# A change to a kernel

A Trainium2 kernel in raw Bass. Each change is traced through the code before it is run; then its result is given, and at the end why.

## The inputs

From the reference program:

~~~python
kernel_name = 'mk_gnn_preln_d4_gnn_r64_31b297'
~~~

The reference program's inputs, by name, type and shape:

~~~text
x: float32 [50000, 128]
src: int32 [12500]
dst: int32 [12500]
edge_type_100: int32 [12500]
L0_gnn_Ws: float32 [3, 128, 128]
L0_gnn_att_src: float32 [3, 128]
L0_gnn_att_dst: float32 [3, 128]
L0_gnn_bias: float32 [3, 128]
L1_gnn_basis_weights: float32 [4, 128, 128]
L1_gnn_coefficients: float32 [100, 4]
L1_gnn_loop_weight: float32 [128, 128]
L2_gnn_W_src: float32 [128, 128]
L2_gnn_attn_src: float32 [8, 16]
L2_gnn_attn_dst: float32 [8, 16]
L2_gnn_bias: float32 [128]
L3_gnn_W_neigh: float32 [128, 128]
L3_gnn_b_neigh: float32 [128]
L3_gnn_W_edge: float32 [128, 256]
L3_gnn_b_edge: float32 [128]
L3_gnn_W_lin: float32 [128, 256]
L3_gnn_b_lin: float32 [128]
~~~

## The kernel

This version passes the check below. Parts that the changes do not touch are left out, as marked.

~~~python
import concourse.bass as bass
from concourse import mybir
from contextlib import ExitStack, contextmanager
from itertools import count
F32 = mybir.dt.float32
I32 = mybir.dt.int32
U8 = mybir.dt.uint8
ALU = mybir.AluOpType
ACT = mybir.ActivationFunctionType
AX = mybir.AxisListType
N = 50000
C = 128
E = 12500
P = 128
BIG = 1.0e30
LN_EPS = 1e-5
# ... lines 17 to 21 left out
class Phase(ExitStack):
    def __init__(self, nc):
        super().__init__()
        self.nc, self.semaphores = nc, []
    def semaphore(self, name):
        self.semaphores.append(self.nc.alloc_semaphore(name))
        return self.semaphores[-1]
# ... lines 29 to 36 left out
class Affine:
    def __init__(self, register, a, b, first=1):
        self.register, self.a, self.b, self.first = register, a, b, first
# ... lines 40 to 63 left out
def stream(eng, *steps):
    deepest = max(lag for _, lag in steps)
    assert deepest <= GE
    with eng.register(f"stream_round_{next(REGISTERS)}") as own:
        def turn(n, round_=None):
            for step, lag in steps:
                if round_ is not None:
                    step(Affine(round_, GE, n - lag, 2), (n - lag) % GE)
                elif 0 <= n - lag < BLOCKS:
                    step(n - lag, (n - lag) % GE)
# ... lines 74 to 81 left out
T = 100
EP = T * P
J = 4
# ... lines 85 to 87 left out
NODES = 50048
# ... lines 89 to 97 left out
    sb = lambda n, s, d=F32: ctx.enter_context(nc.sbuf_tensor("k_" + n, s, d))
# ... lines 99 to 113 left out
    sb = lambda n, s, d=F32: ctx.enter_context(nc.sbuf_tensor("f_" + n, s, d))
# ... lines 115 to 119 left out
        "found": sb("found", [P, T, WORDS], I32),
# ... lines 121 to 135 left out
def keys(nc, w, k, f, t, ins):
    with phase(nc) as ctx:
        sb = lambda n, s, d=F32: ctx.enter_context(nc.sbuf_tensor("q_" + n, s, d))
        sem = lambda n: ctx.semaphore("q_" + n)
# ... lines 140 to 193 left out
        def _(eng):
# ... lines 195 to 202 left out
            rows = lambda x: x.rearrange("o (t p) -> (o t) p", p=P)
            eng.dma_start(rows(t["dst_row"]), RF[:, 0, :]).then_inc(s_pad, 16)
            eng.dma_start(rows(t["src_row"]), RF[:, 1, :]).then_inc(s_pad, 16)
            eng.dma_start(rows(t["type_row"]), RF[:, 2, :]).then_inc(s_pad, 16)
            eng.dma_start(t["dst_pad"][1:EP + 1, :].rearrange("(t p) o -> t (p o)", p=P), RF[:, 0, :]).then_inc(s_pad, 16)
            with nc.allow_non_contiguous_dma(reason="two words"):
                eng.dma_start(t["dst_pad"][0:EP + 2:EP + 1, :], ENDS[:, :]).then_inc(s_pad, 16)
            eng.wait_ge(s_pad, 80)
            eng.dma_start(PN[:, 0, :], t["dst_pad"][0:EP, :].rearrange("(t p) o -> t (p o)", p=P)).then_inc(s_pn, 16)
            eng.dma_start(PN[:, 1, :], t["dst_pad"][2:EP + 2, :].rearrange("(t p) o -> t (p o)", p=P)).then_inc(s_pn, 16)
# ... lines 213 to 227 left out
        def _(eng):
# ... lines 229 to 240 left out
            for c in range(T):
                eng.indirect_dma_start(out=t["maps"], out_offset=bass.IndirectOffsetOnAxis(ap=M1[:, c:c + 1], axis=0),
                                       in_=ID[:, c:c + 1], in_offset=None, bounds_check=NODES * WORDS - 1, oob_is_err=False).then_inc(s_map1, 16)
# ... lines 244 to 271 left out
        def _(eng):
            n = [0]
            def done(ins_):
                n[0] += 1
                ins_.then_inc(s_v, 1)
# ... lines 277 to 352 left out
            STEPS = 5
            def block_of(b, buf, loads):
# ... lines 355 to 357 left out
                rows = lambda x: x.rearrange("p (j q) -> p j q", j=J)
                v.tensor_tensor(EQ[:, :, :], rows(SB_[:, buf, :]), cols(k["src_col"])[:, :, None].to_broadcast([P, J, P]), ALU.is_equal).then_inc(s_loop, 1)
                v.tensor_scalar(OH[:, 0, :], TB[:, buf, :], RELF[:, 0:1], None, ALU.is_equal).then_inc(s_oh, 1)
                eng.wait_ge(s_loop, b * STEPS + 1)
                v.tensor_tensor(EQ[:, :, :], EQ[:, :, :], UPPER[:, None, :].to_broadcast([P, J, P]), ALU.mult).then_inc(s_loop, 1)
                eng.wait_ge(s_loop, b * STEPS + 2)
                v.tensor_reduce(DUP[:, :], EQ[:, :, :], AX.X, ALU.max).then_inc(s_loop, 1)
                eng.wait_ge(s_loop, b * STEPS + 3)
# ... lines 366 to 369 left out
                eng.wait_ge(s_loop, (b + 1) * STEPS)
# ... lines 371 to 379 left out
def rows_found(nc, k, f):
    with phase(nc) as ctx:
        sb = lambda n, s, d=F32: ctx.enter_context(nc.sbuf_tensor("n_" + n, s, d))
        OWNER, OWN, TMP, TMQ = (sb(n, [P, T]) for n in "owner own tmp tmq".split())
        s_v = ctx.semaphore("n_v")
        block = ctx.enter_context(nc.Block())
        @block.vector
        def _(eng):
            v = nc.vector
            n = [0]
            def done(ins_):
                n[0] += 1
                ins_.then_inc(s_v, 1)
                eng.wait_ge(s_v, n[0])
            done(v.tensor_copy(k["map_ix"][:, :], f["found"][:, :, 0]))
            done(v.tensor_copy(OWNER[:, :], f["found"][:, :, 1]))
            for j in range(1, J):
                done(v.tensor_copy(TMP[:, :], f["found"][:, :, 1 + j]))
# ... lines 398 to 405 left out
UNITS = 98
RING = 14
SHORT = 7
class Ticks:
    def __init__(self, ctx, name, first, units=UNITS):
        self.sem, self.first, self.last = ctx.semaphore(name), first, first + units
# ... lines 412 to 414 left out
class Tick:
    def __init__(self, number_, slot, turn, now=None, following=None):
        self.number, self.slot, self.turn, self.now, self.following = number_, slot, turn, now, following
# ... lines 418 to 442 left out
def local_chain(nc, x, out, w, f, t):
# ... lines 444 to 446 left out
    INVERT = 1
# ... lines 448 to 450 left out
    BACK, LAYER = 7, (None, 11, 15, 19)
    AHEAD = 5
    INVERTS = UNITS + STATS[3]
# ... lines 454 to 458 left out
    with phase(nc) as ctx:
        sb = lambda n, s, d=F32: ctx.enter_context(nc.sbuf_tensor("a_" + n, s, d))
        XA, XB = sb("xa", [P, RING, W]), sb("xb", [P, RING, W])
        NR = [sb(f"nr{k}", [P, 2, W]) for k in range(LNS)]
# ... lines 463 to 471 left out
        s_stats = ticks("stats", 0, INVERTS)
        s_diff, s_square, s_var, s_rstd, s_shift = (ticks(n, INVERT, INVERTS) for n in "diff square var rstd shift".split())
# ... lines 474 to 483 left out
        sem = lambda n: ctx.semaphore("a_" + n)
# ... lines 485 to 494 left out
        def _(eng):
            def load(slot, row):
# ... lines 497 to 505 left out
            def turn(s):
                u = s + AHEAD
                if u < UNITS:
                    if u >= RING:
                        eng.wait_ge(s_state[0].sem, u - RING + BACK + 1)
                    load(u % RING, row_of(u))
                u = s - LAYER[3]
                if u >= 0:
                    eng.wait_ge(s_state[3].sem, s + 1)
                    if u == UNITS - 1:
                        eng.wait_ge(stored[(u - 1) % RING], (UNITS - 2) // RING * 16 + 16)
                    store(u % RING, row_of(u))
# ... lines 518 to 531 left out
            for s in range(UNITS - RING, END):
                turn(s)
# ... lines 534 to 540 left out
        def _(eng):
# ... lines 542 to 548 left out
            def index(T):
                if isinstance(T.turn, int):
                    column = 0
                else:
                    column = (T.turn - 2) * PER
                    eng.wait_ge(s_put[GROUPS - 1], (T.turn - 1) * 32)
# ... lines 555 to 558 left out
            def stats(T, k, rows):
                for j in range(J):
                    last = v.bn_stats(ST[:, T.at(0, 2), k * J + j, :], rows[:, cols(j)])
                return last
            def round_(T, k):
                T.done(eng, s_squashed[k])
                h = HT[0][:, T.at(ROUND[k], SHORT), :]
                v.tensor_tensor(h, PS[ROUND_BANK[k]][:, :], h, ALU.add).then_inc(s_grown[k].sem, 1)
            def body(T):
                z = T.at(0, SHORT)
# ... lines 569 to 571 left out
                if T.holds(NORM[3]):
                    T.done_before(eng, s_shift)
                    T.done_before(eng, s_turned[3])
                    for j in range(1, J):
                        n = 3 * J + j
                        last = v.tensor_scalar(NR[3][:, T.at(NORM[3], 2), cols(j)], normed_rows(T, 3)[:, cols(j)],
                                               RS[:, T.at(1, SHORT), n:n + 1], NM[:, T.at(1, SHORT), n:n + 1], ALU.mult, ALU.add)
                    last.then_inc(s_normed_dve.sem, 1)
                if inverts:
                    before = ST[:, T.at(1, 2), :, :]
                    T.done_before(eng, s_stats)
                    v.tensor_tensor(DF[:, z, :], before[:, :, 1], before[:, :, 4], ALU.subtract)
                    v.tensor_tensor(SM[:, z, :], before[:, :, 1], before[:, :, 4], ALU.add)
                    v.scalar_tensor_tensor(QS[:, z, :], before[:, :, 2], LN_EPS * C, before[:, :, 5], ALU.add, ALU.add).then_inc(s_diff.sem, 1)
                last = None
                if T.holds(STATS[0]):
                    eng.wait_ge(loaded[T.at(0, RING)], T.turn * 16 + 16)
                    last = stats(T, 0, XA[:, T.at(0, RING), :])
# ... lines 590 to 600 left out
                if T.holds(BACK):
                    T.done(eng, s_back)
                    if isinstance(T.turn, int):
# ... lines 604 to 606 left out
                    else:
                        eng.wait_ge(stored[T.at(BACK, RING)], (T.turn - (T.slot < BACK)) * 16)
# ... lines 609 to 611 left out
                if T.holds(LAYER[1]):
                    T.done(eng, s_layer[1])
                    rows = XB[:, T.at(LAYER[1], RING), :]
                    v.scalar_tensor_tensor(rows, PS[LAYER_BANK[1]][:, :], 0.0, rows, ALU.max, ALU.add).then_inc(s_state[1].sem, 1)
                if T.holds(STATS[1]):
                    T.done(eng, s_state[0])
                    last = stats(T, 1, XB[:, T.at(STATS[1], RING), :])
                for k in (2, 3):
                    if T.holds(LAYER[k]):
                        T.done(eng, s_layer[k])
                        rows = XB[:, T.at(LAYER[k], RING), :]
                        v.tensor_tensor(rows, PS[LAYER_BANK[k]][:, :], rows, ALU.add).then_inc(s_state[k].sem, 1)
                    if T.holds(STATS[k]):
                        T.done(eng, s_state[k - 1])
                        last = stats(T, k, XB[:, T.at(STATS[k], RING), :])
                if last is not None:
                    last.then_inc(s_stats.sem, 1)
            run_ticks(eng, body, END)
        @block.gpsimd
        def _(eng):
            for s in (s_rstd, s_shift):
# ... lines 633 to 635 left out
            def own(c):
                if c // J:
                    eng.wait_ge(s_owner[c % J], 16 * (c // J))
                eng.indirect_dma_start(out=t["maps"], out_offset=bass.IndirectOffsetOnAxis(ap=f["own_at"][:, c:c + 1], axis=0),
                                       in_=f["number"][:, c:c + 1], in_offset=None, bounds_check=NODES * WORDS - 1,
                                       oob_is_err=False).then_inc(s_owner[c % J], 16)
            def end_rows(T, n):
                group = n // (2 * WIDE)
                c, side = n // 2, n % 2
                if n == 0:
                    eng.wait_ge(s_index, T.turn - 1)
                if n % (2 * WIDE) == 0:
                    eng.wait_ge(s_put[group], (T.turn - 1) * 32)
                    carry_waits(eng, w)
                eng.indirect_dma_start(out=GX[:, side, c, :], out_offset=None, in_=x,
                                       in_offset=bass.IndirectOffsetOnAxis(ap=GI[:, side, c:c + 1], axis=0),
                                       bounds_check=N - 1, oob_is_err=False).then_inc(s_got[group], 16)
            def body(T):
                z = T.at(0, SHORT)
                if T.holds(INVERT, INVERTS):
# ... lines 656 to 658 left out
                    nc.gpsimd.tensor_tensor(NM[:, z, :], NS[:, z, :], RS[:, z, :], ALU.mult).then_inc(s_shift.sem, 1)
# ... lines 660 to 669 left out
        def _(eng):
            for s in (*s_normed, *s_relu, *s_squashed):
                s.stand(eng)
            def norm(T, k):
                if not T.holds(NORM[k]):
                    return
                T.done_before(eng, s_shift)
                T.done_before(eng, s_turned[k])
                for j in range(J if k < 3 else 1):
                    n = k * J + j
                    last = nc.scalar.activation(NR[k][:, T.at(NORM[k], 2), cols(j)], normed_rows(T, k)[:, cols(j)], ACT.Identity,
                                                bias=NM[:, T.at(1, SHORT), n:n + 1], scale=RS[:, T.at(1, SHORT), n:n + 1])
                last.then_inc(s_normed[k].sem, 1)
            def relu(T, k):
# ... lines 684 to 686 left out
                nc.scalar.activation(HT[k][:, T.at(TURN[k], 2 if k else SHORT), :], PS[TURN_BANK[k]][:, :], ACT.Relu).then_inc(s_relu[k].sem, 1)
# ... lines 688 to 707 left out
        def _(eng):
# ... lines 709 to 724 left out
            def turn(T, k):
                if not T.holds(TURN[k]):
                    return
                T.done_before(eng, s_normed[k])
                if k == 3:
                    T.done_before(eng, s_normed_dve)
                free(T, *USES[k])
                for j in range(J):
                    last = nc.tensor.transpose(PS[TURN_BANK[k]][:, cols(j)], NR[k][:, T.at(TURN[k], 2), cols(j)], w["ident"][:, :])
                last.then_inc(s_turned[k].sem, 1)
            def round_(T, k):
# ... lines 736 to 739 left out
                nc.tensor.matmul(PS[ROUND_BANK[k]][:, :], w["aug0"][:, k, 0:C], HT[0][:, T.at(ROUND[k], SHORT), :],
                                 start=True, stop=True).then_inc(s_product[k].sem, 1)
            def back(T):
# ... lines 743 to 746 left out
                for j in range(J):
                    last = nc.tensor.transpose(PS[BACK_BANK][:, cols(j)], HT[0][:, T.at(BACK, SHORT), cols(j)], w["ident"][:, :])
# ... lines 749 to 760 left out
            def body(T):
                turn(T, 0)
                round_(T, 0)
                turn(T, 1)
# ... lines 765 to 767 left out
                turn(T, 2)
                layer(T, 1, w["loop"][:, :])
                turn(T, 3)
# ... lines 771 to 773 left out
def setup(nc, w, ins):
    with phase(nc) as ctx:
        sb = lambda n, s: ctx.enter_context(nc.sbuf_tensor(n, s, F32))
        sem = lambda n: ctx.semaphore(n)
# ... lines 778 to 819 left out
        def _(eng):
            nc.gpsimd.memset(w["ident"][:, :], 0.0).then_inc(s_pool, 1)
            nc.gpsimd.memset(w["ones"][:, :], 1.0).then_inc(s_pool, 1)
            nc.gpsimd.memset(w["ln_eps"][:, :], LN_EPS).then_inc(s_pool, 1)
# ... lines 824 to 854 left out
def alloc_weights(nc, ctx):
    sb = lambda n, s: ctx.enter_context(nc.sbuf_tensor("w_" + n, s, F32))
    w = {
        "carrier": ctx.enter_context(nc.semaphore("carrier")),
# ... lines 859 to 873 left out
class Norms:
    def __init__(self, nc, ctx, name, w):
        sb = lambda x, s: ctx.enter_context(nc.sbuf_tensor(name + x, s, F32))
        sem = lambda x: ctx.semaphore(name + x)
        self.nc, self.w = nc, w
        self.stats, self.moments = sb("_st", [P, GE, 2 * J, 6]), sb("_mv", [P, GE, 2 * J, 2])
        self.var_eps, self.rstd, self.shift = (sb(n, [P, GE, 2 * J]) for n in ("_ve", "_rs", "_sh"))
        self.s_stats, self.s_moments = sem("_stats"), sem("_moments")
        self.s_var_eps, self.s_rstd, self.s_shift = sem("_var_eps"), sem("_rstd"), sem("_shift")
        self.s_normed = [sem("_normed_src"), sem("_normed_dst")]
    def take(self, eng, rows, b, g):
        for n in range(2 * J):
            self.nc.vector.bn_stats(self.stats[:, g, n, :], rows[:, n // J, n % J, :]).then_inc(self.s_stats, 1)
        wait(eng, self.s_stats, (b + 1) * (2 * J))
        carry_waits(eng, self.w)
        for n in range(2 * J):
            self.nc.vector.bn_aggr(self.moments[:, g, n, :], self.stats[:, g, n, :]).then_inc(self.s_moments, 1)
    def invert(self, eng, b, g):
        wait(eng, self.s_moments, (b + 1) * (2 * J))
        self.nc.gpsimd.tensor_tensor(self.var_eps[:, g, :], self.moments[:, g, :, 1], self.w["ln_eps"][:, :], ALU.add).then_inc(self.s_var_eps, 1)
        wait(eng, self.s_var_eps, b + 1)
        self.nc.gpsimd.tensor_tensor(self.rstd[:, g, :], self.var_eps[:, g, :], self.w["neg_half"][:, :], ALU.pow).then_inc(self.s_rstd, 1)
    def shifts(self, eng, b, g):
        wait(eng, self.s_rstd, b + 1)
        carry_waits(eng, self.w)
        self.nc.vector.scalar_tensor_tensor(self.shift[:, g, :], self.moments[:, g, :, 0], -1.0, self.rstd[:, g, :],
                                            ALU.mult, ALU.mult).then_inc(self.s_shift, 1)
    def apply(self, eng, out, rows, side, b, g):
        wait(eng, self.s_rstd, b + 1)
        for j in range(J):
            n = side * J + j
            self.nc.vector.tensor_scalar(out[:, j, :], rows[:, j, :], self.moments[:, g, n, 0:1], self.rstd[:, g, n:n + 1],
                                         ALU.subtract, ALU.mult).then_inc(self.s_normed[side], 1)
    def apply_scalar(self, eng, out, rows, side, b, g):
        wait(eng, self.s_shift, b + 1)
        carry_waits(eng, self.w)
        for j in range(J):
            n = side * J + j
            self.nc.scalar.activation(out[:, j, :], rows[:, j, :], ACT.Identity, bias=self.shift[:, g, n:n + 1],
                                      scale=self.rstd[:, g, n:n + 1]).then_inc(self.s_normed[side], 1)
class Ends:
    def __init__(self, nc, ctx, name, w, k, t, src_table, dst_table, overlay):
        sem = lambda x: ctx.semaphore(name + x)
        self.nc, self.w, self.k, self.t, self.overlay = nc, w, k, t, overlay
        self.src_table, self.dst_table = src_table, dst_table
        self.A = ctx.enter_context(nc.sbuf_tensor(name + "_state", [P, GE, 2, J, C], F32))
        self.IX = ctx.enter_context(nc.sbuf_tensor(name + "_ix", [P, GE, J], I32))
        self.s_index = sem("_index")
        self.s_load = [sem(f"_load{g}") for g in range(GE)]
        self.s_over = [sem(f"_over{g}") for g in range(GE)]
    def load(self, eng, b, g):
        eng.dma_start(self.A[:, g, SRC, :, :], block_rows(self.t[self.src_table], b)).then_inc(self.s_load[g], 16)
        eng.dma_start(self.A[:, g, DST, :, :], block_rows(self.t[self.dst_table], b)).then_inc(self.s_load[g], 16)
    def index(self, eng, b, g):
        wait(eng, self.s_over[g], (b // GE) * (16 * J))
        carry_waits(eng, self.w)
        self.nc.vector.tensor_scalar(self.IX[:, g, :], tiles_of(self.k["map_ix"], b), 0.0, None, ALU.add).then_inc(self.s_index, 1)
    def gather(self, eng, b, g):
        wait(eng, self.s_index, b + 1)
        wait(eng, self.s_load[g], (b // GE + 1) * 32)
        carry_waits(eng, self.w)
        for j in range(J):
            eng.indirect_dma_start(out=self.A[:, g, SRC, j, :], out_offset=None, in_=self.t[self.dst_table],
                                   in_offset=bass.IndirectOffsetOnAxis(ap=self.IX[:, g, j:j + 1], axis=0),
                                   bounds_check=EP - 1, oob_is_err=False).then_inc(self.s_over[g], 16)
    def there(self, eng, b, g, sides=(SRC, DST)):
        if self.overlay and SRC in sides:
            wait(eng, self.s_over[g], (b // GE + 1) * (16 * J))
        wait(eng, self.s_load[g], (b // GE + 1) * 32)
class Moments:
    STEPS = 12
    def __init__(self, nc, ctx, name, w, ring, n):
        sb = lambda x, s, d=F32: ctx.enter_context(nc.sbuf_tensor(name + x, s, d))
        sem = lambda x: ctx.semaphore(name + x)
        self.nc, self.w, self.ring, self.n = nc, w, ring, n
        self.stats, self.moments = sb("_st", [P, ring, n, 6]), sb("_mv", [P, ring, n, 2])
        self.var_eps, self.half, self.square, self.rstd, self.shift = (sb(x, [P, ring, n]) for x in ("_ve", "_hf", "_sq", "_rs", "_sh"))
        self.s_stats, self.s_moments, self.s_newton, self.s_shift = sem("_stats"), sem("_moments"), sem("_newton"), sem("_shift")
    def newton(self, eng, b, step):
        v, g = self.nc.vector, b % self.ring
        ve, half, square, y = self.var_eps[:, g, :], self.half[:, g, :], self.square[:, g, :], self.rstd[:, g, :]
        if step == 0:
            eng.wait_ge(self.s_moments, b + 1)
            v.tensor_scalar(ve, self.moments[:, g, :, 1], LN_EPS, None, ALU.add).then_inc(self.s_newton, 1)
            return
        eng.wait_ge(self.s_newton, b * (self.STEPS - 1) + step)
        if step == 1:
            v.tensor_scalar(half, ve, -0.5, None, ALU.mult)
            v.tensor_scalar(y.bitcast(I32), ve.bitcast(I32), -0.5, 1597463007.0, ALU.mult, ALU.add).then_inc(self.s_newton, 1)
        elif step == self.STEPS - 1:
            v.scalar_tensor_tensor(self.shift[:, g, :], self.moments[:, g, :, 0], -1.0, y, ALU.mult, ALU.mult).then_inc(self.s_shift, 1)
        elif step % 3 == 2:
            v.tensor_tensor(square, y, y, ALU.mult).then_inc(self.s_newton, 1)
        elif step % 3 == 0:
            v.tensor_tensor(square, square, half, ALU.mult).then_inc(self.s_newton, 1)
        else:
            v.scalar_tensor_tensor(y, square, 1.5, y, ALU.add, ALU.mult).then_inc(self.s_newton, 1)
    def turn(self, eng, rows, b, last):
        v = self.nc.vector
        step = 0
        for n in range(self.n):
            if b <= last:
                ins_ = v.bn_stats(self.stats[:, b % self.ring, n, :], rows(n))
                if n == self.n - 1:
                    ins_.then_inc(self.s_stats, 1)
            if b and step < self.STEPS:
                self.newton(eng, b - 1, step)
                step += 1
        if b <= last:
            eng.wait_ge(self.s_stats, b + 1)
        for n in range(self.n):
            if b <= last:
                ins_ = v.bn_aggr(self.moments[:, b % self.ring, n, :], self.stats[:, b % self.ring, n, :])
                if n == self.n - 1:
                    ins_.then_inc(self.s_moments, 1)
            if n % 2 and b and step < self.STEPS:
# ... lines 990 to 1000 stand in the diff
        sem = lambda n: ctx.semaphore(pre + n)
        tables = ("xs", "xd") if first else (f"s{r}", f"d{r}")
        A = sb("a", [P, RING, 2, J, C])
        HT = sb("ht", [P, SHORT, 2, J * C])
        NR = HT[:, :, :, :].rearrange("p g s (j c) -> p g s j c", j=J)
        UP = sb("up", [P, SHORT, J, C]) if sigmoid else None
        XS = sb("xs", [P, SHORT, J, C]) if plus_x else None
        BR = sb("bias", [P, CW])
        mo = Moments(nc, ctx, pre + "mo", w, SHORT, 2 * J) if norm else None
        PT = [[ctx.enter_context(nc.psum_tensor(f"{pre}pt{n}{s}", [P, J, C], F32)) for s in range(2)] for n in range(2)]
        PM = [ctx.enter_context(nc.psum_tensor(f"{pre}pm{n}", [P, J, 256], F32)) for n in range(2)]
        s_bias, s_tp, s_ht, s_sig, s_next, s_plus = (sem(n) for n in "bias tp ht sig next plus".split())
        s_normed, s_mm, s_keep = ([sem(f"{n}{side}") for side in ("src", "dst")] for n in ("normed_", "mm_", "keep_"))
        s_load, s_over, s_out = ([sem(f"{n}{g}") for g in range(RING)] for n in ("load", "over", "out"))
        s_xs = [sem(f"xs{g}") for g in range(SHORT)]
        OUTS = 32 if first else 16
        block = ctx.enter_context(nc.Block())
        cols = lambda j: slice(j * C, (j + 1) * C)
        held = lambda side, b: keep[side][:, b * J:(b + 1) * J, :]
        uses = lambda b: b // RING + 1
        @block.sync
        def _(eng):
            def load(b):
                g = b % RING
                if b >= RING:
                    eng.wait_ge(s_out[g], (uses(b) - 1) * OUTS)
                    eng.wait_ge(s_mm[DST], b - RING + 1)
                for side in (SRC, DST):
                    eng.dma_start(A[:, g, side, :, :], block_rows(t[tables[side]], b)).then_inc(s_load[g], 16)
            def load_x(b):
                if b >= SHORT:
                    eng.wait_ge(s_plus, b - SHORT + 1)
                eng.dma_start(XS[:, b % SHORT, :, :], block_rows(t["xs"], b)).then_inc(s_xs[b % SHORT], 16)
            def store(b):
                g = b % RING
                if first:
                    eng.wait_ge(s_normed[DST], b + 1)
                    eng.dma_start(block_rows(t["d0"], b), A[:, g, DST, :, :]).then_inc(s_out[g], 16)
                eng.wait_ge(s_next, b + 1)
                eng.dma_start(block_rows(t[f"s{r + 1}"], b), A[:, g, SRC, :, :]).then_inc(s_out[g], 16)
            for b in range(RING):
                load(b)
                if plus_x and b < SHORT:
                    load_x(b)
            for b in range(BLOCKS):
                store(b)
                if b and b - 1 + RING < BLOCKS:
                    load(b - 1 + RING)
                if plus_x and b + SHORT < BLOCKS:
# ... lines 1050 to 1055 stand in the diff
                for b in range(BLOCKS):
# ... lines 1057 to 1062 stand in the diff
        def there(eng, b, side=None):
            g = b % RING
            if overlay and side != DST:
                eng.wait_ge(s_over[g], uses(b) * (16 * J))
            eng.wait_ge(s_load[g], uses(b) * 32)
        @block.vector
        def _(eng):
            v = nc.vector
            v.memset(BR[:, :], 0.0).then_inc(s_bias, 1)
            eng.wait_ge(s_bias, 1)
            v.tensor_copy(BR[:, 0:C], bias_row).then_inc(s_bias, 1)
            eng.wait_ge(s_bias, 2)
            wide = BR[:, None, :].to_broadcast([P, J, CW])
            def hold(b):
                for side in (SRC, DST):
                    eng.wait_ge(s_mm[side], b + 1)
                    v.tensor_tensor(held(("src", "dst")[side], b)[:, :, 0:CW], PM[side][:, :, 0:CW], wide, ALU.add).then_inc(s_keep[side], 1)
            def residual(b):
                g, grow = b % RING, UP[:, b % SHORT, :, :] if sigmoid else held("src", b)[:, :, 0:C]
                if sigmoid:
                    eng.wait_ge(s_sig, b + 1)
                else:
                    eng.wait_ge(s_keep[SRC], b + 1)
                if plus_x:
                    eng.wait_ge(s_xs[b % SHORT], (b // SHORT + 1) * 16)
                    v.tensor_tensor(grow, grow, XS[:, b % SHORT, :, :], ALU.add).then_inc(s_plus, 1)
                    eng.wait_ge(s_plus, b + 1)
                there(eng, b, SRC)
                v.tensor_tensor(A[:, g, SRC, :, :], A[:, g, SRC, :, :], grow, ALU.add).then_inc(s_next, 1)
            holds, residuals = (3, 4) if norm else (0, 1)
            for n in range(BLOCKS + residuals):
                if norm and n <= BLOCKS:
                    if n < BLOCKS:
                        there(eng, n)
                    mo.turn(eng, lambda m: A[:, n % RING, m // J, m % J, :], n, BLOCKS - 1)
# ... lines 1098 to 1102 left out
        def _(eng):
            def apply(b):
                g, m = b % RING, b % SHORT
                eng.wait_ge(mo.s_shift, b + 1)
                if normed and b >= SHORT:
                    eng.wait_ge(s_mm[DST], b - SHORT + 1)
                for side in (SRC, DST):
                    for j in range(J):
                        n = side * J + j
                        rows = A[:, g, side, j, :]
                        last = nc.scalar.activation(NR[:, m, side, j, :] if normed else rows, rows, ACT.Identity if normed else ACT.Relu,
                                                    bias=mo.shift[:, m, n:n + 1], scale=mo.rstd[:, m, n:n + 1])
                    last.then_inc(s_normed[side], 1)
            def copy(b):
                for side in (SRC, DST):
                    eng.wait_ge(s_tp, b * 2 + side + 1)
                    if b >= SHORT:
                        eng.wait_ge(s_mm[side], b - SHORT + 1)
                    nc.scalar.activation(HT[:, b % SHORT, side, :], PT[b % 2][side][:, :, :].rearrange("p j c -> p (j c)"),
                                         ACT.Relu if normed else ACT.Copy).then_inc(s_ht, 1)
            def squash(b):
                eng.wait_ge(s_keep[SRC], b + 1)
                if b >= SHORT:
                    eng.wait_ge(s_next, b - SHORT + 1)
                nc.scalar.activation(UP[:, b % SHORT, :, :], held("src", b)[:, :, 0:C], ACT.Sigmoid).then_inc(s_sig, 1)
# ... lines 1128 to 1136 left out
        def _(eng):
            def turn(b):
                for side in (SRC, DST):
                    if norm:
                        eng.wait_ge(s_normed[side], b + 1)
                    else:
                        there(eng, b, side)
                    if b >= 2:
                        eng.wait_ge(s_ht, (b - 2) * 2 + side + 1)
                    for j in range(J):
                        rows = NR[:, b % SHORT, side, j, :] if normed else A[:, b % RING, side, j, :]
                        last = nc.tensor.transpose(PT[b % 2][side][:, j, :], rows, w["ident"][:, :])
                    last.then_inc(s_tp, 1)
            def product(b):
                for side in (SRC, DST):
# ... lines 1152 to 1154 left out
                    for j in range(J):
                        last = nc.tensor.matmul(PM[side][:, j, 0:CW], HT[:, b % SHORT, side, cols(j)], rhs, start=True, stop=True)
                    last.then_inc(s_mm[side], 1)
            products = 1 if norm else 0
            for n in range(BLOCKS + products):
                if n < BLOCKS:
                    turn(n)
                if 0 <= n - products:
                    product(n - products)
def attend(nc, w, k, r, heads, keep, wm, ws, whole):
    H = heads
    with phase(nc) as ctx:
        pre = f"t{r}_"
        sb = lambda n, s, d=F32: ctx.enter_context(nc.sbuf_tensor(pre + n, s, d))
        sem = lambda n: ctx.semaphore(pre + n)
# ... lines 1170 to 1179 left out
        s_v, s_rows, s_edge, s_edge_t, s_carry, s_carry_t, s_exp_in, s_exp, s_alpha, s_cols = (
            sem(n) for n in "v rows edge edge_t carry carry_t exp_in exp alpha cols".split())
# ... lines 1182 to 1215 left out
        def _(eng):
# ... lines 1217 to 1219 left out
            def done(ins_):
                n[0] += 1
                ins_.then_inc(s_v, 1)
# ... lines 1223 to 1286 left out
def aggregate(nc, w, k, t, r, kind, heads, keep, wm, ws, plus_x, first, f=None):
    H = heads
    sigmoid = kind == "sigmoid"
    BANKS = -(-BLOCKS // J)
    with phase(nc) as ctx:
        pre = f"c{r}_"
        sb = lambda n, s, d=F32: ctx.enter_context(nc.sbuf_tensor(pre + n, s, d))
        sem = lambda n: ctx.semaphore(pre + n)
# ... lines 1295 to 1297 left out
        A = sb("a", [P, GE, J, C])
# ... lines 1299 to 1310 left out
        s_load = [sem(f"load{g}") for g in range(GE)]
        s_xd = [sem(f"xd{g}") for g in range(GE)]
        s_out = [sem(f"out{g}") for g in range(GE)]
        block = ctx.enter_context(nc.Block())
        heads_of = lambda x: x.rearrange("p j (h c) -> p j h c", h=H)
        over = lambda x: x[:, :, :, None].to_broadcast([P, J, H, C // H])
        rows = lambda side, b: tiles_of(keep[side], b)[:, :, 0:C]
# ... lines 1318 to 1321 left out
        def _(eng):
            def load(b, g):
# ... lines 1324 to 1326 left out
                    eng.dma_start(KB[:, g, :, :].rearrange("p j q -> p (j q)"),
                                  t["dst_row"][0:1, bass.ds(number(b) * (J * P), J * P)].to_broadcast([P, J * P])).then_inc(s_kb[g], 16)
                else:
                    wait(eng, s_wide, b - GE + 1)
                    carry_waits(eng, w)
                    eng.dma_start(SEL8[:, g, :, :].rearrange("p j q -> p (j q)"), sel_rows(b)).then_inc(s_sel_in[g], 16)
                wait(eng, s_out[g], (b // GE) * 16)
                carry_waits(eng, w)
                eng.dma_start(A[:, g, :, :], block_rows(t[f"d{r}"], b)).then_inc(s_load[g], 16)
                if plus_x:
                    eng.dma_start(XD[:, g, :, :], block_rows(t["xd"], b)).then_inc(s_xd[g], 16)
            def store_sel(b, g):
                wait(eng, s_sel, b + 1)
                carry_waits(eng, w)
                eng.dma_start(sel_rows(b), SEL8[:, g, :, :].rearrange("p j q -> p (j q)")).then_inc(s_sel_out[g], 16)
            def store(b, g):
                wait(eng, s_next, b + 1)
                carry_waits(eng, w)
                eng.dma_start(block_rows(t[f"d{r + 1}"], b), A[:, g, :, :]).then_inc(s_out[g], 16)
            stream(eng, (load, 0), *([(store_sel, 2)] if first else []), (store, 3))
            for g in range(GE):
                eng.wait_ge(s_out[g], 16 * ROUNDS_E)
                if first:
                    eng.wait_ge(s_sel_out[g], 16 * ROUNDS_E)
        if first:
            s_found = sem("found")
# ... lines 1353 to 1358 stand in the diff
                eng.wait_ge(s_found, 16 * T)
        if plus_x:
            @block.gpsimd
            def _(eng):
                def plus(b, g):
                    wait(eng, s_load[g], (b // GE + 1) * 16)
                    wait(eng, s_xd[g], (b // GE + 1) * 16)
                    nc.gpsimd.tensor_tensor(A[:, g, :, :], A[:, g, :, :], XD[:, g, :, :], ALU.add).then_inc(s_x, 1)
                stream(eng, (plus, 0))
        @block.vector
        def _(eng):
            v = nc.vector
            def select(b, g):
                wait(eng, s_kb[g], (b // GE + 1) * 16)
                wait(eng, s_sel_out[g], (b // GE) * 16)
                wait(eng, s_wide, b - GE + 1)
                carry_waits(eng, w)
                v.tensor_tensor(SEL8[:, g, :, :], KB[:, g, :, :], tiles_of(k["dst_col"], b)[:, :, None].to_broadcast([P, J, P]), ALU.is_equal).then_inc(s_sel, 1)
            def messages(b, g):
                v.tensor_tensor(heads_of(rows("src", b)), heads_of(rows("src", b)), over(tiles_of(wm, b)[:, :, 0:H]), ALU.mult).then_inc(s_ms, 1)
            stream(eng, (messages, 0))
            for b in range(ON_ACT, BLOCKS):
                v.tensor_tensor(heads_of(rows("dst", b)), heads_of(rows("dst", b)), over(tiles_of(ws, b)[:, :, 0:H]), ALU.mult).then_inc(s_own, 1)
            eng.wait_ge(s_new_pe, 1)
            eng.wait_ge(s_endt, 16 * (2 * J + 2))
            v.tensor_tensor(NEW[:, :, :], PN[0:T, :, :], ENDT[:, 2:4, :], ALU.add).then_inc(s_new, 1)
# ... lines 1385 to 1387 left out
            def update(b, g):
                wait(eng, s_pe, b + 1)
                carry_waits(eng, w)
                v.tensor_tensor(PS[g][:, :, :], PS[g][:, :, :], rows("dst", b), ALU.add).then_inc(s_u, 1)
            def add(b, g):
                wait(eng, s_sig if sigmoid else s_u, b + 1)
                wait(eng, s_load[g], (b // GE + 1) * 16)
# ... lines 1395 to 1454 left out
def relate(nc, w, k, t, r):
    M = C + 1
    with phase(nc) as ctx:
        pre = f"r{r}_"
        sb = lambda n, s: ctx.enter_context(nc.sbuf_tensor(pre + n, s, F32))
        sem = lambda n: ctx.semaphore(pre + n)
        ps = lambda n, s: ctx.enter_context(nc.psum_tensor(pre + n, s, F32))
        ends = Ends(nc, ctx, pre + "ends", w, k, t, f"s{r}", f"d{r}", True)
        A = ends.A
        HT = sb("ht", [P, GE, 2, J * C])
        NR = HT[:, :, :, :].rearrange("p g s (j c) -> p g s j c", j=J)
# ... lines 1466 to 1480 left out
        s_out = [sem(f"out{g}") for g in range(GE)]
        block = ctx.enter_context(nc.Block())
        @block.sync
        def _(eng):
            def load(b, g):
                wait(eng, s_out[g], (b // GE) * 32)
                carry_waits(eng, w)
                ends.load(eng, b, g)
# ... lines 1489 to 1492 left out
            def store(b, g):
                wait(eng, s_next, b + 1)
                carry_waits(eng, w)
                eng.dma_start(block_rows(t[f"s{r + 1}"], b), A[:, g, SRC, :, :]).then_inc(s_out[g], 16)
                wait(eng, s_next_dst, b + 1)
                carry_waits(eng, w)
                eng.dma_start(block_rows(t[f"d{r + 1}"], b), A[:, g, DST, :, :]).then_inc(s_out[g], 16)
            stream(eng, (load, 0), (store, 4))
            for g in range(GE):
                eng.wait_ge(s_out[g], 32 * ROUNDS_E)
# ... lines 1503 to 1512 left out
        def _(eng):
# ... lines 1514 to 1516 left out
            def stats(b, g):
# ... lines 1518 to 1555 left out
            stream(eng, (lambda b, g: ends.index(eng, b, g), 0), (degree, 4), (stats, 2), (mix, 3), (apply, 2), (select, 2), (finish, 4))
# ... lines 1557 to 1575 left out
        def _(eng):
            eng.wait_ge(s_zero, 2)
            def turn(b, g):
                for side in (SRC, DST):
                    wait(eng, nb.s_normed[side], (b + 1) * J)
                    wait(eng, s_ht, (b - 1) * 2 + side + 1)
                    for j in range(J):
                        last = nc.tensor.transpose(PT[side][:, j, :], NR[:, g, side, j, :], w["ident"][:, :])
                    last.then_inc(s_tp, 1)
# ... lines 1585 to 1608 left out
            stream(eng, (turn, 0), (product, 0), (tiles, 0))
def edge_messages(nc, w, k, t, r, out):
    M = C + 1
    MAP, HOLD, ACC, OUT = range(4)
    with phase(nc) as ctx:
        sb = lambda n, s, d=F32: ctx.enter_context(nc.sbuf_tensor("e_" + n, s, d))
        sem = lambda n: ctx.semaphore("e_" + n)
        IX = sb("ix", [P, GE, 4, J], I32)
        A = sb("a", [P, GE, 2, J, C])
        HT = sb("ht", [P, GE, 2, J * C])
        NR = HT[:, :, :, :].rearrange("p g s (j c) -> p g s j c", j=J)
# ... lines 1620 to 1633 left out
        s_load = [sem(f"load{g}") for g in range(GE)]
        s_over = [sem(f"over{g}") for g in range(GE)]
        s_hold = [sem(f"hold{g}") for g in range(GE)]
        s_out = [sem(f"out{g}") for g in range(GE)]
# ... lines 1638 to 1641 left out
        def _(eng):
            def load(b, g):
                wait(eng, s_sz_out[g], (b // GE) * 16)
                carry_waits(eng, w)
                eng.dma_start(A[:, g, SRC, :, :], block_rows(t[f"s{r}"], b)).then_inc(s_load[g], 16)
# ... lines 1647 to 1657 left out
            stream(eng, (load, 0), (store, 3))
# ... lines 1659 to 1662 left out
        def _(eng):
            def gather(b, g, what, side, j, s):
                eng.indirect_dma_start(out=A[:, g, side, j, :], out_offset=None, in_=t[f"d{r}"],
                                       in_offset=bass.IndirectOffsetOnAxis(ap=IX[:, g, what, j:j + 1], axis=0),
                                       bounds_check=EP - 1, oob_is_err=False).then_inc(s, 16)
            def transfers(j):
                def states(b, g):
                    if j == 0:
                        wait(eng, s_ix, b + 1)
                        wait(eng, s_load[g], (b // GE + 1) * 16)
                        wait(eng, s_out[g], (b // GE) * (16 * J))
                    carry_waits(eng, w)
                    gather(b, g, MAP, SRC, j, s_over[g])
                    gather(b, g, HOLD, DST, j, s_hold[g])
                def results(b, g):
# ... lines 1678 to 1684 left out
                    eng.indirect_dma_start(out=out, out_offset=bass.IndirectOffsetOnAxis(ap=IX[:, g, OUT, j:j + 1], axis=0),
                                           in_=A[:, g, DST, j, :], in_offset=None,
                                           bounds_check=N - 1, oob_is_err=False).then_inc(s_out[g], 16)
# ... lines 1688 to 1690 left out
            for g in range(GE):
                eng.wait_ge(s_out[g], 16 * J * ROUNDS_E)
        @block.vector
        def _(eng):
            v = nc.vector
            v.memset(MS[:, :, :, C:M], 1.0).then_inc(s_one, 1)
            def index(b, g):
                for s in (s_out[g], s_over[g], s_hold[g]):
# ... lines 1699 to 1705 left out
            def stats(b, g):
                wait(eng, s_over[g], (b // GE + 1) * (16 * J))
# ... lines 1708 to 1732 left out
            stream(eng, (stats, 2), (apply, 2), (index, 0), (select, 2), (combine, 2), (messages, 2))
# ... lines 1734 to 1761 left out
        def _(eng):
            eng.wait_ge(s_one, 1)
            def turn(b, g):
                for side in (SRC, DST):
                    wait(eng, nb.s_normed[side], (b + 1) * J)
                    wait(eng, s_ht, (b - 1) * 2 + side + 1)
                    for j in range(J):
                        last = nc.tensor.transpose(PT[side][:, j, :], NR[:, g, side, j, :], w["ident"][:, :])
                    last.then_inc(s_tp, 1)
# ... lines 1771 to 1795 left out
            stream(eng, (turn, 0), (product, 0), (edges, 0))
def edge_outputs(nc, w, k, t, out):
    M = C + 1
    with phase(nc) as ctx:
        sb = lambda n, s, d=F32: ctx.enter_context(nc.sbuf_tensor("o_" + n, s, d))
        sem = lambda n: ctx.semaphore("o_" + n)
        IX = sb("ix", [P, GE, J], I32)
# ... lines 1803 to 1810 left out
        s_load = [sem(f"load{g}") for g in range(GE)]
        s_out = [sem(f"out{g}") for g in range(GE)]
        block = ctx.enter_context(nc.Block())
        before = lambda b, g: b - (1 if g == 0 else 2)
        @block.sync
        def _(eng):
            def load(b, g):
                wait(eng, s_out[g], (b // GE) * (16 * J))
                carry_waits(eng, w)
                eng.dma_start(ACC[:, g, :, :], block_rows(t["acc"], b)).then_inc(s_load[g], 16)
                eng.dma_start(GT[:, g, :], t["gt"][bass.ds(number(b) * P, P), :]).then_inc(s_load[g], 16)
                eng.dma_start(SZ[:, g, :, :], block_rows(t["sz"], b)).then_inc(s_load[g], 16)
            stream(eng, (load, 0))
        @block.gpsimd
        def _(eng):
            def write(b, g):
# ... lines 1827 to 1829 left out
                for j in range(J):
                    eng.indirect_dma_start(out=out, out_offset=bass.IndirectOffsetOnAxis(ap=IX[:, g, j:j + 1], axis=0),
                                           in_=SZ[:, g, j, :], in_offset=None,
                                           bounds_check=N - 1, oob_is_err=False).then_inc(s_out[g], 16)
            stream(eng, (write, 0))
            for g in range(GE):
                eng.wait_ge(s_out[g], 16 * J * ROUNDS_E)
        @block.vector
        def _(eng):
            v = nc.vector
            def count_(b, g):
                wait(eng, s_out[g], (b // GE) * (16 * J))
                carry_waits(eng, w)
                v.tensor_scalar(IX[:, g, :], tiles_of(k["out_s_ix"], b), 0.0, None, ALU.add).then_inc(s_ix, 1)
                wait(eng, s_load[g], (b // GE + 1) * 48)
# ... lines 1845 to 1858 left out
        def _(eng):
            def turn(b, g):
                wait(eng, s_load[g], (b // GE + 1) * 48)
                wait(eng, s_s, before(b, g) + 1)
                for j in range(J):
                    last = nc.tensor.transpose(PT[g % 2][:, j, :], ACC[:, g, j, 0:C], w["ident"][:, :])
                last.then_inc(s_tp, 1)
# ... lines 1866 to 1931 left out
~~~

## The check

Each version is built for the chip and then run in the instruction-level simulator with its race detector on. The run must end, and the outputs must be finite and agree with the reference within bounds. A version can fail by a data race, a semaphore race, a deadlock, NaN or inf, wrong values, a read of memory that it has not written, or a refusal by the build. The simulator fills memory that was never written with NaN and refuses most reads of bytes that still belong to an earlier tile. The race detector takes semaphore waits and drains, with what follows from them, as order. Queue order serves between TensorE's matmuls and transposes, except in the row-tile case below; on another engine it does not order a compute instruction's write after an earlier compute instruction's read, whatever the distance. It also counts as data races, when nothing orders them, two engines on one PSUM bank and 32-partition quadrant, reads included; two matmuls from different row tiles of one tiling mode into one bank and quadrant; and two Pool instructions in which different Q7 cores both read or both write the same 16 partitions, the cores being counted from each operand's start partition. A wait on an engine's compute instruction covers its earlier compute instructions. Most reads of SBUF or PSUM bytes last written under another tensor's name are refused, padding included.

## Change 1, to the kernel above

~~~diff
--- before.py
+++ after.py
@@ -990,11 +990,61 @@
                 self.newton(eng, b - 1, step)
                 step += 1
         assert not b or step == self.STEPS
+class Moments:
+    STEPS = 12
+    def __init__(self, nc, ctx, name, w, ring, n):
+        sb = lambda x, s, d=F32: ctx.enter_context(nc.sbuf_tensor(name + x, s, d))
+        sem = lambda x: ctx.semaphore(name + x)
+        self.nc, self.w, self.ring, self.n = nc, w, ring, n
+        self.stats, self.moments = sb("_st", [P, ring, n, 6]), sb("_mv", [P, ring, n, 2])
+        self.var_eps, self.half, self.square, self.rstd, self.shift = (sb(x, [P, ring, n]) for x in ("_ve", "_hf", "_sq", "_rs", "_sh"))
+        self.s_stats, self.s_moments, self.s_newton, self.s_shift = sem("_stats"), sem("_moments"), sem("_newton"), sem("_shift")
+    def newton(self, eng, b, step):
+        v, g = self.nc.vector, b % self.ring
+        ve, half, square, y = self.var_eps[:, g, :], self.half[:, g, :], self.square[:, g, :], self.rstd[:, g, :]
+        if step == 0:
+            eng.wait_ge(self.s_moments, b + 1)
+            v.tensor_scalar(ve, self.moments[:, g, :, 1], LN_EPS, None, ALU.add).then_inc(self.s_newton, 1)
+            return
+        eng.wait_ge(self.s_newton, b * (self.STEPS - 1) + step)
+        if step == 1:
+            v.tensor_scalar(half, ve, -0.5, None, ALU.mult)
+            v.tensor_scalar(y.bitcast(I32), ve.bitcast(I32), -0.5, 1597463007.0, ALU.mult, ALU.add).then_inc(self.s_newton, 1)
+        elif step == self.STEPS - 1:
+            v.scalar_tensor_tensor(self.shift[:, g, :], self.moments[:, g, :, 0], -1.0, y, ALU.mult, ALU.mult).then_inc(self.s_shift, 1)
+        elif step % 3 == 2:
+            v.tensor_tensor(square, y, y, ALU.mult).then_inc(self.s_newton, 1)
+        elif step % 3 == 0:
+            v.tensor_tensor(square, square, half, ALU.mult).then_inc(self.s_newton, 1)
+        else:
+            v.scalar_tensor_tensor(y, square, 1.5, y, ALU.add, ALU.mult).then_inc(self.s_newton, 1)
+    def turn(self, eng, rows, b, last):
+        v = self.nc.vector
+        step = 0
+        for n in range(self.n):
+            if b <= last:
+                ins_ = v.bn_stats(self.stats[:, b % self.ring, n, :], rows(n))
+                if n == self.n - 1:
+                    ins_.then_inc(self.s_stats, 1)
+            if b and step < self.STEPS:
+                self.newton(eng, b - 1, step)
+                step += 1
+        if b <= last:
+            eng.wait_ge(self.s_stats, b + 1)
+        for n in range(self.n):
+            if b <= last:
+                ins_ = v.bn_aggr(self.moments[:, b % self.ring, n, :], self.stats[:, b % self.ring, n, :])
+                if n == self.n - 1:
+                    ins_.then_inc(self.s_moments, 1)
+            if n % 2 and b and step < self.STEPS:
+                self.newton(eng, b - 1, step)
+                step += 1
+        assert not b or step == self.STEPS
 def project(nc, w, k, t, r, heads, rhs, bias_row, kind, plus_x, keep):
     CW = C + 2 * heads
     first, normed = kind == "first", kind == "normed"
     sigmoid, norm, overlay = not normed, kind != "plain", not first
-    RING, SHORT = 7, 3
+    RING, SHORT, FLIGHT = 7, 3, 4
     with phase(nc) as ctx:
         pre = f"p{r}_"
         sb = lambda n, s, d=F32: ctx.enter_context(nc.sbuf_tensor(pre + n, s, d))
@@ -1050,6 +1100,10 @@
                     load_x(b + SHORT)
             for g in range(RING):
                 eng.wait_ge(s_out[g], OUTS * len(range(g, BLOCKS, RING)))
+        def landed(eng, m):
+            if m >= 0:
+                b, j = divmod(m, J)
+                eng.wait_ge(s_over[b % RING], (uses(b) - 1) * (16 * J) + 16 * (j + 1))
         if overlay:
             @block.gpsimd
             def _(eng):
@@ -1057,6 +1111,7 @@
                     g = b % RING
                     eng.wait_ge(s_load[g], uses(b) * 32)
                     for j in range(J):
+                        landed(eng, b * J + j - FLIGHT)
                         eng.indirect_dma_start(out=A[:, g, SRC, j, :], out_offset=None, in_=t[f"d{r}"],
                                                in_offset=bass.IndirectOffsetOnAxis(ap=k["map_ix"][:, b * J + j:b * J + j + 1], axis=0),
                                                bounds_check=EP - 1, oob_is_err=False).then_inc(s_over[g], 16)
@@ -1353,6 +1408,8 @@
             @block.gpsimd
             def _(eng):
                 for n in range(T):
+                    if n >= J:
+                        eng.wait_ge(s_found, 16 * (n - J + 1))
                     eng.indirect_dma_start(out=f["found"][:, n, :], out_offset=None, in_=t["maps"].rearrange("(n a) o -> n (a o)", a=WORDS),
                                            in_offset=bass.IndirectOffsetOnAxis(ap=f["map_at"][:, n:n + 1], axis=0),
                                            bounds_check=NODES - 1, oob_is_err=False).then_inc(s_found, 16)
~~~

### Trace

1. Hunks in order.
 - A second `class Moments`, placed after the first, with the same name and methods; it touches `_st`, `_mv`, `_ve`, `_hf`, `_sq`, `_rs`, `_sh` and four semaphores per instance.
 - `RING, SHORT, FLIGHT = 7, 3, 4` in `project`: a new Python constant.
 - `landed(eng, m)` in `project`: a wait on `s_over[b % RING]` at `(uses(b) - 1) * (16 * J) + 16 * (j + 1)`.
 - `landed(eng, b * J + j - FLIGHT)` ahead of every indirect gather on the Pool queue in `project`.
 - In `aggregate`, under `if first:`, `eng.wait_ge(s_found, 16 * (n - J + 1))` ahead of each found-gather with `n >= J`.

2. The second `Moments`. Does it change any instruction? Compared line by line with the class above it, `__init__`, `newton` and `turn` carry the same bodies, `STEPS = 12` included. The later definition rebinds the name, and `project` looks it up only when called, so at most one object is built per call as before. No tensor is allocated by the class statement itself. The emitted instructions are the same, so nothing turns on this hunk.

3. Names in the new helper. `landed` uses `divmod`, `J`, `RING`, `uses` and `s_over`. `uses = lambda b: b // RING + 1` and the list `s_over` are defined earlier in `project`. `FLIGHT` is bound at the top. For `kind == "first"`, `overlay` is False and `landed` is never called. The build meets ordinary `wait_ge` instructions on the Pool engine, so no operand rule is involved.

4. Loop by hand in `project`. `T = 100` and `J = 4` give 25 blocks if `BLOCKS` is `T // J`; its line is left out, though the argument needs only a few blocks.
 - Block 0, `m = -4..-1`: no wait. Four gathers go out, each `.then_inc(s_over[0], 16)`.
 - Block 1, j = 0: `landed(0)` gives b = 0, j = 0: wait `s_over[0] >= 16`. Then a gather into `s_over[1]`.
 - Block 1, j = 1: `landed(1)`: wait `s_over[0] >= 32`. j = 2: 48. j = 3: 64.
 - Block 8, j = 0: `landed(28)` gives b = 7, j = 0, `uses(7) = 2`: wait `s_over[0] >= 64 + 16 = 80`.
 - Block 24, j = 3: `landed(95)` gives b = 23, j = 3, slot 2, `uses(23) = 4`: wait `s_over[2] >= 192 + 64 = 256`.

5. Can these waits hang? Each names gathers already issued earlier on the same queue: the gather for `m` precedes the wait by four issues, and all four of its block are out. Those DMAs depend on nothing after their issue, so 16, 32, 48 and 64 all arrive. For block 7 the base of 64 on `s_over[0]` was reached by block 0. The wait on `s_load` above it is unchanged, and the sync loader waits on `s_out` and `s_mm`, which depend only on earlier blocks' gathers. No cycle appears.

6. What meets the wait `s_over[0] >= 16` at block 1, j = 0? At that point gathers j = 0, 1, 2, 3 of block 0 are all issued, all adding 16 to the same semaphore, with no wait among them, since `m < 0` skips it for the whole of block 0. Is there an order between their completions? The Trainium skill's DMA page says that two DMAs through the same engine and queue are not ordered by it, and that a DMA's share of the count comes from up to 16 engines that finish independently. So 16 may come from gather 0, gather 3, or single increments of all four. The helper is named `landed` for gather `m`, but the value does not identify `m`. The same page warns of exactly this: with two DMAs in flight on one semaphore, a wait for the earlier one's count can be filled by the later one's increments, and it asks for one semaphore per in-flight slot. The suspicion stands: different increments can meet this wait.

7. How does that differ from the waits of the version above? `there` waits `uses(b) * (16 * J)`, i.e. 64 with four gathers outstanding: every increment is needed, so only one set can meet it. The following use of `s_over[0]`, block 7, is issued after `s_load[0] >= 64`; that load follows `s_out[0]`, hence `s_next`, hence `there` for block 0. So 64 is complete before the next increment starts. In the printed `own`, the 16-step waits use `s_owner[c % J]`, one semaphore per gather in flight. The new values 16, 32 and 48 are partial counts; only 64 is a full one. The discrepancy is real, not a matter of a different constant.

8. `s_found` in `aggregate`. n = 0..3 go out with no wait. n = 4 waits `s_found >= 16` with gathers 0, 1, 2 and 3 in flight on one semaphore; n = 5 waits 32 with gathers 1 to 4 possibly in flight; n = 50 waits 752; n = 99 waits `16 * 96 = 1536` with 0..98 issued, a total of 1584. Each target lies below the sum of issued increments by 48, so any mixture of the last gathers may satisfy it. The same fault, now at every trip from 4 to 99. The closing `eng.wait_ge(s_found, 16 * T)` remains a full count.

9. Do data depend on the partial counts? In `project` the readers of `A[:, g, SRC, ...]` pass through `there`, with the full 64. In `aggregate` the full 1600 closes the Pool program. Each gather writes its own rows or column of `found`. So no reader consumes a row on the strength of 16, and neither a data race nor wrong values follow from the new waits. The waits act as throttles, which leaves the results right on any order, yet the wait itself remains one that unordered increments can satisfy.

10. Order of meeting. `aggregate` with `first` and `project` with `overlay` both carry the fault, and whichever runs first shows it; both are structural, on every schedule, because four increments to one semaphore have no order. No hang, build refusal, NaN or unwritten read was found. The doubt left is whether the detector takes increments of one Pool DMA queue as ordered; the skill's statement on DMA ordering speaks against that. The forecast is a semaphore race at a partial-count wait on `s_found` or `s_over`.

Verdict before the run: it fails with a semaphore race (chance of passing: 13 in 100).

### Result

The version failed with a semaphore race.

~~~text
SemaphoreRace: Pool (I-12335) waits for semaphore $147 c0_found >= 16, which can be met by Pool (I-12323) (incremented it to 16) and also by Pool (I-12332) (incremented it to 64): on hardware the wait may pass after either.
~~~

## Trying a fix

Step 8 found it: I-12335 waits for c0_found >= 16 at `n = 4`, and I-12323 (to 16) or I-12332 (to 64) can meet it. Step 6 has the same slip on `s_over`. Each flight lane needs its own semaphore, with readers and closing wait counting every lane.

~~~diff
--- before.py
+++ after.py
@@ -1062,5 +1062,6 @@
         s_bias, s_tp, s_ht, s_sig, s_next, s_plus = (sem(n) for n in "bias tp ht sig next plus".split())
         s_normed, s_mm, s_keep = ([sem(f"{n}{side}") for side in ("src", "dst")] for n in ("normed_", "mm_", "keep_"))
-        s_load, s_over, s_out = ([sem(f"{n}{g}") for g in range(RING)] for n in ("load", "over", "out"))
+        s_load, s_out = ([sem(f"{n}{g}") for g in range(RING)] for n in ("load", "out"))
+        s_over = [sem(f"over{g}") for g in range(FLIGHT)]
         s_xs = [sem(f"xs{g}") for g in range(SHORT)]
         OUTS = 32 if first else 16
@@ -1103,6 +1104,5 @@
         def landed(eng, m):
             if m >= 0:
-                b, j = divmod(m, J)
-                eng.wait_ge(s_over[b % RING], (uses(b) - 1) * (16 * J) + 16 * (j + 1))
+                eng.wait_ge(s_over[m % FLIGHT], 16 * (m // FLIGHT + 1))
         if overlay:
             @block.gpsimd
@@ -1115,9 +1115,10 @@
                         eng.indirect_dma_start(out=A[:, g, SRC, j, :], out_offset=None, in_=t[f"d{r}"],
                                                in_offset=bass.IndirectOffsetOnAxis(ap=k["map_ix"][:, b * J + j:b * J + j + 1], axis=0),
-                                               bounds_check=EP - 1, oob_is_err=False).then_inc(s_over[g], 16)
+                                               bounds_check=EP - 1, oob_is_err=False).then_inc(s_over[(b * J + j) % FLIGHT], 16)
         def there(eng, b, side=None):
             g = b % RING
             if overlay and side != DST:
-                eng.wait_ge(s_over[g], uses(b) * (16 * J))
+                for j in range(J):
+                    landed(eng, b * J + j)
             eng.wait_ge(s_load[g], uses(b) * 32)
         @block.vector
@@ -1405,14 +1406,15 @@
                     eng.wait_ge(s_sel_out[g], 16 * ROUNDS_E)
         if first:
-            s_found = sem("found")
+            s_found = [sem(f"found{j}") for j in range(J)]
             @block.gpsimd
             def _(eng):
                 for n in range(T):
                     if n >= J:
-                        eng.wait_ge(s_found, 16 * (n - J + 1))
+                        eng.wait_ge(s_found[n % J], 16 * (n // J))
                     eng.indirect_dma_start(out=f["found"][:, n, :], out_offset=None, in_=t["maps"].rearrange("(n a) o -> n (a o)", a=WORDS),
                                            in_offset=bass.IndirectOffsetOnAxis(ap=f["map_at"][:, n:n + 1], axis=0),
-                                           bounds_check=NODES - 1, oob_is_err=False).then_inc(s_found, 16)
-                eng.wait_ge(s_found, 16 * T)
+                                           bounds_check=NODES - 1, oob_is_err=False).then_inc(s_found[n % J], 16)
+                for j in range(J):
+                    eng.wait_ge(s_found[j], 16 * len(range(j, T, J)))
         if plus_x:
             @block.gpsimd
~~~

Every lane has one gather in flight, and its next increment is issued only after a Pool wait that counted the earlier ones, so each count has one meaning, also for the readers in `there`. `aggregate` with `first` gains three semaphores; `project` needs three fewer. The remaining risks are a left-out use of `s_over` by ring slot and the semaphore total; both look small, since the printed readers go through `there`. Chance of passing: 88 in 100.

The patched version passed the check.

The run confirms the cause: no semaphore race is left on `s_found` or `s_over`, though the patched version was not run on a chip. The patch cures the fault: at most one gather per lane is outstanding, and each throttle wait needs that lane's full count. It gives up nothing of the change, since up to four gathers may still be in flight. The hunks for `project` and `aggregate` ran together, so neither is tested alone.

## Why change 1 failed

The rule comes from the message and the Trainium skill's DMA page: a queue does not order the completions of its DMAs, and two in flight on one semaphore can fill each other's count. Before the change `s_found` was awaited only at `16 * T` = 1600, the full sum, which only all increments together can meet.

On a chip the wait could pass early, but the printed readers of gathered rows stand behind full counts, so only the throttle loosens.

The trace in hindsight. Steps 6 and 8 decided it. One slip in step 8: "gathers 1 to 4 possibly in flight" at n = 5. The earlier wait for 16 does not identify gather 0, so gathers 0 to 4 may be in flight, which is step 6's own argument. Step 7 likens the transfers of `own` to gathers; with `out=t["maps"]` and an `out_offset` they are scatters, which does not change its comparison.

The result settles step 10's doubt: the checker does not take increments from one Pool queue as ordered. The fault on `s_over` is not in the message. There the waits at j = 3 ask for the full count, so only those at j = 0 to 2 were loose. In the patched version a reader in `there` may find a lane already raised by a later gather; that is safe, because the later increment is ordered after those that the reader's wait counted.

To carry over. When a throttle wait is added to a stream of DMAs, compare its target with all increments already issued on that semaphore; if the target is smaller, and the increments that it leaves out are not ordered after those that it counts, it does not identify a DMA. A semaphore for each in-flight slot mends that and keeps the DMAs in flight; a wait for the full count is also safe, but it drains all the DMAs on that semaphore.
